# A change to a kernel

A Trainium2 kernel in Tile. Each change is traced through the code before it is run; then its result is given, and at the end why.

## The inputs

From the reference program:

~~~python
kernel_name = 'mk_cond_seq_d2_seqx_r2_9f001e'
~~~

The reference program's inputs, by name, type and shape:

~~~text
x: float32 [8, 512, 512]
cond_1024: float32 [8, 512]
mask_BxSxSx11_ik0: int32 [8, 512, 512, 11]
L0_cond_W_self: float32 [512, 1024]
L0_cond_b_self: float32 [512]
L0_cond_w_bias: float32 [11]
L0_cond_b_bias: float32 []
L0_cond_Wq: float32 [2, 512, 512]
L0_cond_bq: float32 [2, 512]
L0_cond_Wk: float32 [2, 512, 512]
L0_cond_bk: float32 [2, 512]
L0_cond_Wout: float32 [2, 16, 32, 512]
L0_cond_bout: float32 [2, 512]
L1_cond_ln_g: float32 [512]
L1_cond_ln_b: float32 [512]
L1_cond_Wg: float32 [512, 512]
L1_cond_bg: float32 [512]
L1_cond_Wb: float32 [512, 512]
L1_cond_bb: float32 [512]
L1_cond_Wqkv: float32 [1536, 512]
L1_cond_bqkv: float32 [1536]
L1_cond_Wp: float32 [512, 512]
L1_cond_bp: float32 [512]
L1_cond_W1: float32 [2048, 512]
L1_cond_b1: float32 [2048]
L1_cond_W2: float32 [512, 2048]
L1_cond_b2: float32 [512]
~~~

## The kernel

This version passes the check below.

~~~python
import math
from contextlib import ExitStack
import concourse.bass as bass
import concourse.tile as tile
from concourse import mybir
from concourse.masks import make_identity
from concourse._compat import with_exitstack
F32 = mybir.dt.float32
BF16 = mybir.dt.bfloat16
I32 = mybir.dt.int32
AF = mybir.ActivationFunctionType
ALU = mybir.AluOpType
AX = mybir.AxisListType
PSUM = bass.MemoryType.PSUM
DRAM = bass.MemoryType.DRAM
B, N, F = 8, 512, 512
P = 128
C = N // P
H = 16
DH = F // H
HG = H // 4
NG = 20
D2 = 2 * NG
HM = H * D2
KB = HM // P
L = 11
BH = B // 2
MH = BH * NG
BIG = 9000000000000000.0
EPS = 1e-05
COLS = ["bk0", "bk1", "bq0", "bq1", "bg", "bb", "ln_g", "ln_b", "b_q", "b_k"]
ROW_BP, ROW_BV, ROW_BOUT, ROW_SELF = 0, 1, 2, 4
@with_exitstack
def graph_then_self_attention(ctx: ExitStack, tc: tile.TileContext, x, cond_t, adj, w_self_t, wq, wk_t,
                              wout_t, wg_t, wb_t, wqkv_t, wp_t, cols, rows, edge, out):
    nc = tc.nc
    def blocks(ap):
        return ap.rearrange("(c p) f -> p c f", p=P)
    const = ctx.enter_context(tc.tile_pool(name="const", bufs=1))
    dram = ctx.enter_context(tc.tile_pool(name="dram", bufs=1, space=DRAM))
    ident = const.tile([P, P], F32, name="ident")
    make_identity(nc, ident)
    vec = const.tile([P, len(COLS), C], F32, name="vec")
    col = {name: vec[:, i, :] for i, name in enumerate(COLS)}
    edge_bc = const.tile([P, L + 1], F32, name="edge_bc")
    minus_half = const.tile([P, C], F32, name="minus_half")
    nc.vector.memset(minus_half, -0.5)
    gates_t = const.tile([P, 2, C, B], F32, name="gates_t")
    gates = dram.tile([B, 2, F], F32, name="gates")
    mid = dram.tile([B, N, F], F32, name="mid")
    c_d = dram.tile([B, 6, F], BF16, name="c_d")
    q_d = dram.tile([B, 3, HM], BF16, name="q_d")
    vo_d = dram.tile([B, 2, NG, F], F32, name="vo_d")
    with ExitStack() as l0:
        w0 = l0.enter_context(tc.tile_pool(name="w0", bufs=1))
        xp = l0.enter_context(tc.tile_pool(name="xp", bufs=3))
        two = l0.enter_context(tc.tile_pool(name="two", bufs=2))
        three = l0.enter_context(tc.tile_pool(name="three", bufs=3))
        pro = l0.enter_context(tc.tile_pool(name="pro", bufs=1))
        wring = l0.enter_context(tc.tile_pool(name="wring", bufs=4))
        ps = l0.enter_context(tc.tile_pool(name="ps0", bufs=4, space=PSUM))
        ps_p = l0.enter_context(tc.tile_pool(name="ps_p", bufs=2, space=PSUM))
        l0.enter_context(tc.manual_schedule())
        def bank(name):
            return ps.tile([P, 512], F32, tag="bank", name=name)
        def pair(name):
            return ps_p.tile([P, 2, 512], F32, tag="pair", name=name)
        def weight(name, src):
            t = wring.tile([P, C, F], F32, tag="w", name=name)
            nc.sync.dma_start(t, blocks(src))
            return t
        cond_sb = pro.tile([P, C, B], F32, name="cond_sb")
        nc.sync.dma_start(cond_sb, blocks(cond_t))
        x_kv = wring.tile([MH, 2, F], F32, tag="w", name="x_kv")
        for i in range(2):
            for b in range(BH):
                nc.sync.dma_start(x_kv[NG * b:NG * (b + 1), i, :], x[BH * i + b, 0:NG, :])
        wc = weight("wc", w_self_t[F:2 * F, :])
        ws = w0.tile([P, C, F], F32, name="ws")
        nc.sync.dma_start(ws, blocks(w_self_t[0:F, :]))
        nc.sync.dma_start(vec, cols.rearrange("p (k c) -> p k c", c=C))
        nc.sync.dma_start(edge_bc, edge.partition_broadcast(P))
        def room(name):
            return w0.tile([P, 3 * C * HM], F32, tag="kq3", name=name)
        early = room("early")
        cw = early[:B + 1, 0:F]
        nc.sync.dma_start(cw[B:B + 1, :], rows[ROW_SELF:ROW_SELF + 1, :])
        X = {}
        def load_x(b):
            X[b] = xp.tile([P, C, F], F32, tag="x", name=f"x_{b}")
            nc.sync.dma_start(X[b], blocks(x[b]))
        load_x(0)
        A1, WK = {}, {}
        def load_a1(half, c, i):
            a1 = pro.tile([MH, P // 2, L], I32, tag="a1", bufs=3, name=f"a1_{half}_{c}_{i}")
            at = c * P + i * (P // 2)
            for b in range(BH):
                nc.gpsimd.dma_start(a1[NG * b:NG * (b + 1)], adj[BH * half + b, 0:NG, at:at + P // 2, :])
            A1[half, c, i] = a1
        for d in range(2):
            WK[d] = weight(f"wk{d}", wk_t[d])
        ones = const.tile([1, P], F32, name="ones")
        nc.vector.memset(ones, 1.0)
        ones_b = const.tile([3, P], BF16, name="ones_b")
        nc.vector.memset(ones_b, 1.0)
        head = pro.tile([P, 4], F32, name="head")
        nc.vector.memset(head, 0.0)
        for j in range(4):
            nc.vector.memset(head[DH * j:DH * (j + 1), j:j + 1], 1.0)
        def edges(src, parts, n, mask, bias, tag):
            total = pro.tile([P, n], F32, tag=f"{tag}_total", name=f"{tag}_total") if tag == "e1" else \
                two.tile([P, n], F32, tag=f"{tag}_total", bufs=1, name=f"{tag}_total")
            nc.vector.tensor_reduce(total[:parts], src, AX.X, ALU.add)
            nc.vector.tensor_scalar(mask, total[:parts], 0.0, None, ALU.is_gt)
            prod = pro.tile([P, n, L], F32, tag=f"{tag}_prod", name=f"{tag}_prod") if tag == "e1" else \
                two.tile([P, n, L], F32, tag=f"{tag}_prod", bufs=1, name=f"{tag}_prod")
            nc.vector.tensor_tensor(prod[:parts], src, edge_bc[:parts, None, 0:L].to_broadcast([parts, n, L]), ALU.mult)
            nc.vector.tensor_reduce(total[:parts], prod[:parts], AX.X, ALU.add)
            nc.vector.tensor_scalar(bias, total[:parts], edge_bc[:parts, L:L + 1], None, ALU.add)
        mask1 = w0.tile([P, B, C, NG], F32, name="mask1")
        add1 = w0.tile([P, B, C, NG], F32, name="add1")
        def incoming(half, c):
            both = pro.tile([MH, 2, P], F32, tag="both", name=f"both_{half}_{c}")
            for i in range(2):
                load_a1(half, c, i)
            for i in range(2):
                at = slice(i * P // 2, (i + 1) * P // 2)
                edges(A1[half, c, i], MH, P // 2, both[:, 0, at], both[:, 1, at], "e1")
            pt = bank(f"pt_{half}_{c}")
            for i, dst in enumerate((mask1, add1)):
                nc.tensor.transpose(pt[:, i * P:i * P + MH], both[:, i, :], ident[:MH, :MH])
                nc.scalar.copy(dst[:, BH * half:BH * (half + 1), c, :],
                               pt[:, i * P:i * P + MH].rearrange("p (b m) -> p b m", b=BH))
        def three_terms(src, terms, rest):
            left = src
            for i in range(3):
                nc.vector.tensor_copy(terms[:, i], left)
                if i < 2:
                    nc.vector.tensor_tensor(rest, left, terms[:, i], ALU.subtract)
                    left = rest
        pcw = bank("pcw")
        for k in range(C):
            nc.tensor.matmul(pcw[:B, :], cond_sb[:, k, :], wc[:, k, :], start=(k == 0), stop=(k == C - 1))
        nc.scalar.copy(cw[:B, :], pcw[:B, :])
        c_terms = early[:B + 1, 2 * F:2 * F + 3 * F // 2].bitcast(BF16).rearrange("p (i n) -> p i n", i=3)
        three_terms(cw, c_terms, early[:B + 1, F:2 * F])
        for i in range(3):
            nc.sync.dma_start(c_d[:, i, :], c_terms[0:B, i, :])
            for b in range(B):
                nc.sync.dma_start(c_d[b:b + 1, 3 + i, :], c_terms[B:B + 1, i, :])
        c_all = early[:6, 4 * F:8 * F].bitcast(BF16).rearrange("p (b n) -> p b n", b=B)
        nc.sync.dma_start(c_all, c_d.rearrange("b i n -> i b n"))
        def live_rows(src, parts, n, dst, name):
            sums = two.tile([P, n, 1], F32, tag=f"sums{n}", name=f"sums_{name}")
            nc.vector.tensor_reduce(sums[:parts], src, AX.X, ALU.add)
            lt = two.tile([P, n, 6], F32, tag=f"lt{n}", name=f"lt_{name}")
            nc.gpsimd.memset(lt, 1.0)
            nc.vector.tensor_scalar(lt[:parts, :, 0:3], sums[:parts].to_broadcast([parts, n, 3]), 0.0, None, ALU.not_equal)
            pl = bank(f"pl_{name}")
            for c in range(n):
                nc.tensor.transpose(pl[:6, c * parts:(c + 1) * parts], lt[:parts, c, :], ident[:parts, :parts])
            nc.scalar.copy(dst, pl[:6, :n * parts])
        vtk = early[:, 8 * F:8 * F + 2 * C * MH].rearrange("p (c m) -> p c m", c=C)
        for i in range(2):
            pv = bank(f"pvk_{i}")
            for f in range(C):
                nc.tensor.transpose(pv[:, f * MH:(f + 1) * MH], x_kv[:, i, f * P:(f + 1) * P], ident[:MH, :MH])
            (nc.scalar.copy if i else nc.vector.tensor_copy)(
                vtk[:, :, i * MH:(i + 1) * MH], pv[:, :C * MH].rearrange("p (f m) -> p f m", f=C))
        live_kv = pro.tile([6, 2 * MH], BF16, name="live_kv")
        live_rows(x_kv, MH, 2, live_kv, "kv")
        VT, LIVE, SF, CR, QR = {}, {}, {}, {}, {}
        def turn_x(b, f):
            if f == 0:
                VT[b] = two.tile([P, C, N], F32, tag="vt", bufs=1, name=f"vt_{b}")
            pv = bank(f"pv_{b}_{f}")
            for c in range(C):
                nc.tensor.transpose(pv[:, c * P:(c + 1) * P], X[b][:, c, f * P:(f + 1) * P], ident)
            nc.scalar.copy(VT[b][:, f, :], pv)
        def live_of(b):
            CR[b] = two.tile([6, F], BF16, tag="c_row", name=f"c_row_{b}")
            nc.sync.dma_start(CR[b], c_d[b])
            LIVE[b] = two.tile([6, N], BF16, tag="live", name=f"live_{b}")
            live_rows(X[b], P, C, LIVE[b], f"{b}")
        def self_feat(b, f):
            if f == 0:
                SF[b] = two.tile([P, C, N], F32, tag="sf", name=f"sf_{b}")
            psf = bank(f"psf_{b}_{f}")
            cut = slice(f * P, (f + 1) * P)
            for k in range(C):
                nc.tensor.matmul(psf, ws[:, k, cut], VT[b][:, k, :], start=(k == 0), stop=False)
            nc.tensor.matmul(psf, CR[b][:, cut], LIVE[b], start=False, stop=True)
            (nc.scalar.copy if f % 2 else nc.vector.tensor_copy)(SF[b][:, f, :], psf)
        sfk = pro.tile([P, C, 2 * MH], F32, name="sfk")
        psk = [pair(f"psk_{i}") for i in range(2)]
        for f in range(C):
            o = psk[f // 2][:, f % 2, :2 * MH]
            cut = slice(f * P, (f + 1) * P)
            for k in range(C):
                nc.tensor.matmul(o, ws[:, k, cut], vtk[:, k, :], start=(k == 0), stop=False)
        for f in range(C):
            for b in range(B):
                at = slice(b * NG, (b + 1) * NG)
                nc.tensor.matmul(psk[f // 2][:, f % 2, at], c_all[:, b, f * P:(f + 1) * P], live_kv[:, at],
                                 start=False, stop=(b == B - 1))
            if f % 2:
                nc.vector.tensor_copy(sfk[:, f - 1:f + 1, :], psk[f // 2][:, :, :2 * MH])
        live_of(0)
        for f in range(C):
            turn_x(0, f)
        load_x(1)
        for f in range(C):
            self_feat(0, f)
        kt = pro.tile([P, 2, HG, 2 * MH], F32, name="kt")
        later = room("later")
        bout = later[:1, 4 * HM * 2:4 * HM * 2 + 2 * F].rearrange("p (d n) -> p d n", d=2)
        nc.sync.dma_start(bout, rows[ROW_BOUT:ROW_BOUT + 2, :].unsqueeze(0))
        nk = B * HG * D2
        kqb = later[:4, 0:nk]
        for d in range(2):
            for g2 in range(2):
                pk = pair(f"pk_{d}_{g2}")
                for g in (2 * g2, 2 * g2 + 1):
                    o = pk[:, g % 2, :2 * MH]
                    for k in range(C):
                        nc.tensor.matmul(o, WK[d][:, k, g * P:(g + 1) * P], sfk[:, k, :], start=(k == 0), stop=(k == C - 1))
                    nc.vector.tensor_scalar(kt[:, d, g, :], o, col[f"bk{d}"][:, g:g + 1], 1.0 / math.sqrt(DH), ALU.add, ALU.mult)
        for d in range(2):
            bqh = pro.tile([P, HG, 4], F32, tag="bqh", bufs=2, name=f"bqh_{d}")
            for g in range(HG):
                nc.vector.tensor_scalar(bqh[:, g, :], head, col[f"bq{d}"][:, g:g + 1], None, ALU.mult)
            pb = pair(f"pb_{d}")
            for g in range(HG):
                nc.tensor.matmul(pb[:4, g // 2, (g % 2) * 2 * MH:(g % 2 + 1) * 2 * MH], bqh[:, g, :], kt[:, d, g, :],
                                 start=True, stop=True)
            for g in range(HG):
                nc.scalar.copy(kqb.rearrange("p (b g e) -> p b g e", b=B, g=HG)[:, :, g, d * NG:(d + 1) * NG],
                               pb[:4, g // 2, (g % 2) * 2 * MH:(g % 2 + 1) * 2 * MH].rearrange("p (b m) -> p b m", b=B))
        q_terms = later[:4, 2 * nk:2 * nk + 3 * nk // 2].bitcast(BF16).rearrange("p (i n) -> p i n", i=3)
        three_terms(kqb, q_terms, later[:4, nk:2 * nk])
        for i in range(3):
            for j in range(4):
                nc.sync.dma_start(q_d[:, i].rearrange("b (g j e) -> b g j e", g=HG, j=4)[:, :, j, :].unsqueeze(0),
                                  q_terms[j:j + 1, i, :].rearrange("p (b g e) -> p b g e", b=B, g=HG))
        KQ = {}
        def keys(half):
            wq_sb = [weight(f"wq{d}_{half}", wq[d]) for d in range(2)]
            most = room(f"kq3_{half}").rearrange("p (b f e) -> p b f e", b=3, f=C)
            last = two.tile([P, C, HM], F32, tag="kq1", name=f"kq1_{half}")
            for i in range(3):
                KQ[BH * half + i] = most[:, i]
            KQ[BH * half + 3] = last
            n = 0
            for f in range(C):
                for d in range(2):
                    pq = [pair(f"pq_{half}_{f}_{d}_{i}") for i in range(2)]
                    for g in range(HG):
                        for j in range(4):
                            on = slice(DH * j, DH * (j + 1))
                            nc.tensor.matmul(pq[j // 2][:, j % 2, g * MH:(g + 1) * MH], wq_sb[d][on, g, f * P:(f + 1) * P],
                                             kt[on, d, g, half * MH:(half + 1) * MH], start=True, stop=True)
                    for j in range(4):
                        src = pq[j // 2][:, j % 2, :HG * MH].rearrange("p (g b m) -> p g b m", g=HG, b=BH)
                        n += 1
                        copy = nc.scalar.copy if n % 2 else nc.vector.tensor_copy
                        copy(most[:, :, f, :].rearrange("p b (g j e) -> p g j b e", g=HG, j=4)[:, :, j, :, d * NG:(d + 1) * NG],
                             src[:, :, 0:3, :])
                        copy(last[:, f, :].rearrange("p (g j e) -> p g j e", g=HG, j=4)[:, :, j, d * NG:(d + 1) * NG],
                             src[:, :, 3, :])
        vo = w0.tile([P, 2, KB, P], F32, name="vo")
        nc.gpsimd.memset(vo, 0.0)
        WO = {}
        def out_weights(d, half):
            if half == 0:
                WO[d] = weight(f"wo{d}", wout_t[d])
            pw = bank(f"pw_{d}_{half}")
            for k in range(C):
                nc.tensor.matmul(pw[:MH, :], sfk[:, k, half * MH:(half + 1) * MH], WO[d][:, k, :], start=(k == 0), stop=False)
            nc.tensor.matmul(pw[:MH, :], ones[:, :MH], bout[:, d, :], start=False, stop=True)
            vot = pro.tile([MH, F], F32, tag="vot", bufs=2, name=f"vot_{d}_{half}")
            nc.scalar.copy(vot, pw[:MH, :])
            for b in range(BH):
                nc.sync.dma_start(vo_d[BH * half + b, d], vot[NG * b:NG * (b + 1), :])
        def load_vo(b):
            src = vo_d[b].rearrange("d m f -> (d m) f")
            for h in range(H):
                r, end = h * D2, (h + 1) * D2
                while r < end:
                    i = r // P
                    to = min(end, (i + 1) * P)
                    at = DH * h - 96 * i
                    nc.sync.dma_start(vo[r - i * P:to - i * P, b % 2, i, at:at + DH],
                                      src[r - h * D2:to - h * D2, DH * h:DH * (h + 1)])
                    r = to
        MASK, ADD = {}, {}
        def outgoing(b):
            QR[b] = two.tile([3, HM], BF16, tag="q_row", name=f"q_row_{b}")
            nc.sync.dma_start(QR[b], q_d[b])
            m0 = two.tile([P, C, NG], F32, tag="m0", bufs=1, name=f"m0_{b}")
            s0 = two.tile([P, C, NG], F32, tag="s0", bufs=1, name=f"s0_{b}")
            for i in range(2):
                on = slice(2 * i, 2 * i + 2)
                a0 = two.tile([P, 2, NG * L], I32, tag="a0", name=f"a0_{b}_{i}")
                nc.gpsimd.dma_start(a0, adj[b, i * N // 2:(i + 1) * N // 2, 0:NG, :].rearrange("(c p) m l -> p c (m l)", p=P))
                edges(a0.rearrange("p c (m l) -> p (c m) l", l=L), P, 2 * NG,
                      m0[:, on].rearrange("p c m -> p (c m)"), s0[:, on].rearrange("p c m -> p (c m)"), "e0")
            MASK[b] = two.tile([P, C, 2, NG], F32, tag="mask", name=f"mask_{b}")
            ADD[b] = two.tile([P, C, 2, NG], F32, tag="add", name=f"add_{b}")
            for d, (m, s) in enumerate(((m0, s0), (mask1[:, b], add1[:, b]))):
                nc.gpsimd.tensor_copy(MASK[b][:, :, d, :], m)
                far = two.tile([P, C, NG], F32, tag="far", bufs=1, name=f"far_{b}_{d}")
                nc.gpsimd.tensor_scalar(far, m, 1.0, BIG, ALU.subtract, ALU.mult)
                nc.gpsimd.tensor_tensor(ADD[b][:, :, d, :], s, far, ALU.add)
        T, WT = {}, {}
        def scores0(b, c):
            cut = slice(c * P, (c + 1) * P)
            pss = pair(f"pss_{b}_{c}")
            for i in range(2):
                on = slice(i * HM // 2, (i + 1) * HM // 2)
                o = pss[:, i, :HM // 2]
                for k in range(C):
                    nc.tensor.matmul(o, SF[b][:, k, cut], KQ[b][:, k, on], start=(k == 0), stop=False)
                nc.tensor.matmul(o, ones_b, QR[b][:, on], start=False, stop=True)
            t = three.tile([P, H, D2], F32, tag="t", name=f"t_{b}_{c}")
            nh = H // 2
            for i in range(2):
                nc.vector.tensor_tensor(t[:, i * nh:(i + 1) * nh], pss[:, i, :HM // 2].rearrange("p (h e) -> p h e", h=nh),
                                        MASK[b][:, c, None].rearrange("p o d m -> p o (d m)").to_broadcast([P, nh, D2]), ALU.mult)
            nc.gpsimd.tensor_tensor(t, t, ADD[b][:, c, None].rearrange("p o d m -> p o (d m)").to_broadcast([P, H, D2]), ALU.add)
            T[b, c] = t
        def softmax0(b, c):
            t = T[b, c]
            tv = t.rearrange("p h (d m) -> p (h d) m", d=2)
            top = three.tile([P, 2 * H, 1], F32, tag="top", name=f"top_{b}_{c}")
            nc.vector.tensor_reduce(top, tv, AX.X, ALU.max)
            nc.gpsimd.tensor_tensor(tv, tv, top.to_broadcast([P, 2 * H, NG]), ALU.subtract)
            nc.scalar.activation(tv, tv, AF.Exp)
            den = three.tile([P, 2 * H, 1], F32, tag="den", name=f"den_{b}_{c}")
            nc.vector.tensor_reduce(den, tv, AX.X, ALU.add)
            nc.vector.reciprocal(den, den)
            nc.gpsimd.tensor_tensor(tv, tv, den.to_broadcast([P, 2 * H, NG]), ALU.mult)
        def turn_weights(b, c):
            flat = T[b, c].rearrange("p h e -> p (h e)")
            pt = pair(f"ptw_{b}_{c}").rearrange("p a n -> p (a n)")
            for i in range(KB):
                nc.tensor.transpose(pt[:, i * P:(i + 1) * P], flat[:, i * P:(i + 1) * P], ident)
            wt = two.tile([P, KB, P], F32, tag="wt", name=f"wt_{b}_{c}")
            nc.scalar.copy(wt, pt[:, :KB * P].rearrange("p (i n) -> p i n", i=KB))
            WT[b, c] = wt
        def result0(b, c):
            cut = slice(c * P, (c + 1) * P)
            po = bank(f"po_{b}_{c}")
            for g in range(HG):
                nc.tensor.matmul(po[:, g * P:(g + 1) * P], SF[b][:, g, cut], ident, is_transpose=True, start=(g == 0), stop=False)
            for i in range(KB):
                nc.tensor.matmul(po[:, 96 * i:96 * i + P], WT[b, c][:, i, :], vo[:, b % 2, i, :], start=False, stop=(i == KB - 1))
            nc.vector.scalar_tensor_tensor(X[b][:, c, :], po, 0.0, X[b][:, c, :], ALU.max, ALU.add)
            nc.scalar.dma_start(mid[b, c * P:(c + 1) * P, :], X[b][:, c, :])
        def gate_vectors():
            pg = bank("pg")
            for i, (src, name) in enumerate(((wg_t, "wg"), (wb_t, "wb"))):
                w = weight(name, src)
                for f in range(C):
                    at = (i * C + f) * B
                    for k in range(C):
                        nc.tensor.matmul(pg[:, at:at + B], w[:, k, f * P:(f + 1) * P], cond_sb[:, k, :],
                                         start=(k == 0), stop=(k == C - 1))
            gb = pro.tile([P, 2, C, B], F32, name="gb")
            for i, name in enumerate(("bg", "bb")):
                nc.vector.tensor_tensor(gb[:, i], pg[:, i * C * B:(i + 1) * C * B].rearrange("p (c b) -> p c b", b=B),
                                        col[name].unsqueeze(2).to_broadcast([P, C, B]), ALU.add)
            for i, name in enumerate(("ln_g", "ln_b")):
                nc.vector.tensor_tensor(gates_t[:, i], gb[:, 0], col[name].unsqueeze(2).to_broadcast([P, C, B]), ALU.mult)
            nc.vector.tensor_tensor(gates_t[:, 1], gates_t[:, 1], gb[:, 1], ALU.add)
            for i in range(2):
                pr = bank(f"pr_{i}")
                for f in range(C):
                    nc.tensor.transpose(pr[:B, f * P:(f + 1) * P], gates_t[:, i, f, :], ident)
                gate_rows = pro.tile([B, F], F32, tag="vot", bufs=2, name=f"gate_rows_{i}")
                nc.scalar.copy(gate_rows, pr[:B, :])
                nc.sync.dma_start(gates[:, i, :], gate_rows)
        for c in range(C):
            incoming(0, c)
        for d in range(2):
            for half in range(2):
                out_weights(d, half)
        keys(0)
        load_vo(0)
        outgoing(0)
        live_of(1)
        for f in range(C):
            turn_x(1, f)
        load_x(2)
        slots = [(b, c) for b in range(B) for c in range(C)]
        scores0(*slots[0])
        softmax0(*slots[0])
        scores0(*slots[1])
        for n, (b, c) in enumerate(slots):
            if n + 1 < len(slots):
                softmax0(*slots[n + 1])
            if n + 2 < len(slots):
                scores0(*slots[n + 2])
            turn_weights(b, c)
            if c < 2 and b + 1 < B:
                for f in (2 * c, 2 * c + 1):
                    self_feat(b + 1, f)
            if c >= 2 and b + 2 < B:
                for f in (2 * (c - 2), 2 * (c - 2) + 1):
                    turn_x(b + 2, f)
            result0(b, c)
            if c == 0 and b + 1 < B:
                outgoing(b + 1)
            if c == 1:
                if b + 1 < B:
                    load_vo(b + 1)
                if b + 2 < B:
                    live_of(b + 2)
            if c == C - 1 and b + 3 < B:
                load_x(b + 3)
            if b < 2 and c >= 2:
                incoming(1, 2 * b + c - 2)
            if b == 2 and c == 0:
                gate_vectors()
            if b == 3 and c == 1:
                keys(1)
    att_scale = 1.0 / math.sqrt(F)
    w1 = ctx.enter_context(tc.tile_pool(name="w1", bufs=1, reuse_waits="tile"))
    xq = ctx.enter_context(tc.tile_pool(name="xq", bufs=3, reuse_waits="tile"))
    zh = ctx.enter_context(tc.tile_pool(name="zh", bufs=1, reuse_waits="tile"))
    qkp = ctx.enter_context(tc.tile_pool(name="qkp", bufs=10, reuse_waits="tile"))
    vp = ctx.enter_context(tc.tile_pool(name="vp", bufs=2, reuse_waits="tile"))
    aop = ctx.enter_context(tc.tile_pool(name="aop", bufs=6, reuse_waits="tile"))
    gp = ctx.enter_context(tc.tile_pool(name="gp", bufs=1, reuse_waits="tile"))
    op = ctx.enter_context(tc.tile_pool(name="op", bufs=2, reuse_waits="tile"))
    ep = ctx.enter_context(tc.tile_pool(name="ep", bufs=8, reuse_waits="tile"))
    tp = ctx.enter_context(tc.tile_pool(name="tp", bufs=5, reuse_waits="tile"))
    small = ctx.enter_context(tc.tile_pool(name="small", bufs=4, reuse_waits="tile"))
    ps_s = ctx.enter_context(tc.tile_pool(name="ps_s1", bufs=2, space=PSUM))
    ps_g = ctx.enter_context(tc.tile_pool(name="ps_g1", bufs=3, space=PSUM))
    ps_a = ctx.enter_context(tc.tile_pool(name="ps_a1", bufs=1, space=PSUM))
    def bank(name):
        return ps_g.tile([P, 512], F32, tag="bank", name=name)
    wqkv = [w1.tile([P, C, F], F32, tag=f"wqkv{i}", name=f"wqkv{i}") for i in range(3)]
    for i in range(3):
        nc.sync.dma_start(wqkv[i], blocks(wqkv_t[i]))
    wp = w1.tile([P, C, F], F32, name="wp")
    nc.sync.dma_start(wp, blocks(wp_t))
    row_bc = w1.tile([P, 2, F], F32, name="row_bc")
    nc.sync.dma_start(row_bc, rows[0:2, :].partition_broadcast(P))
    def statistics(src, n, name):
        mv = small.tile([P, n, 2], F32, tag=f"mv{n}", name=f"mv_{name}")
        for i in range(n):
            st = small.tile([P, 6], F32, tag="st", name=f"st_{name}_{i}")
            nc.vector.bn_stats(st, src[:, i, :])
            nc.vector.bn_aggr(mv[:, i, :], st)
        rstd = small.tile([P, n], F32, tag=f"rstd{n}", name=f"rstd_{name}")
        nc.vector.tensor_scalar(rstd, mv[:, :, 1], EPS, None, ALU.add)
        nc.gpsimd.tensor_tensor(rstd, rstd, minus_half[:, :n], ALU.pow)
        return mv, rstd
    X, Z, HT, Q, K, V, AO, GATE = {}, {}, {}, {}, {}, {}, {}, {}
    def fetch(b):
        X[b] = xq.tile([P, C, F], F32, tag="xq", name=f"xq_{b}")
        nc.sync.dma_start(X[b], blocks(mid[b]))
    def norm(b):
        mv, rstd = statistics(X[b], C, f"{b}")
        Z[b] = zh.tile([P, C, F], F32, tag="z", name=f"z_{b}")
        for c in range(C):
            nc.vector.tensor_scalar(Z[b][:, c, :], X[b][:, c, :], mv[:, c, 0:1], rstd[:, c:c + 1], ALU.subtract, ALU.mult)
        nc.gpsimd.tensor_tensor(X[b], X[b], row_bc[:, ROW_BP:ROW_BP + 1, :].to_broadcast([P, C, F]), ALU.add)
    def turn(b, f):
        if f == 0:
            HT[b] = zh.tile([P, C, N], F32, tag="ht", name=f"ht_{b}")
        pz = bank(f"pz_{b}_{f}")
        for c in range(C):
            nc.tensor.transpose(pz[:, c * P:(c + 1) * P], Z[b][:, c, f * P:(f + 1) * P], ident)
        nc.scalar.activation(HT[b][:, f, :], pz, AF.Identity, bias=gates_t[:, 1, f, b:b + 1], scale=gates_t[:, 0, f, b:b + 1])
    class Group:
        def __init__(self, name, stationary, moving, after):
            self.name, self.stationary, self.moving, self.after = name, stationary, moving, after
        def half(self, n):
            if n == 0:
                self.out = bank(self.name)
            for k in (2 * n, 2 * n + 1):
                nc.tensor.matmul(self.out, self.stationary(k), self.moving(k), start=(k == 0), stop=(k == C - 1))
            if n == 1:
                self.after(self.out)
    def q_or_k(b, i, f):
        def after(out):
            dst = qkp.tile([P, N], F32, tag="qk", name=f"{'qk'[i]}_{b}_{f}")
            nc.scalar.activation(dst, out, AF.Identity, bias=col["b_q" if i == 0 else "b_k"][:, f:f + 1])
            (Q, K)[i][b, f] = dst
        return Group(f"pqk_{b}_{i}_{f}", lambda k: wqkv[i][:, k, f * P:(f + 1) * P], lambda k: HT[b][:, k, :], after)
    def value(b, c):
        def after(out):
            if c == 0:
                V[b] = vp.tile([P, C, F], F32, tag="v", name=f"v_{b}")
            nc.vector.tensor_tensor(V[b][:, c, :], out, row_bc[:, ROW_BV, :], ALU.add)
        return Group(f"pv1_{b}_{c}", lambda k: HT[b][:, k, c * P:(c + 1) * P], lambda k: wqkv[2][:, k, :], after)
    def project(b, c):
        def after(out):
            if c == 0:
                GATE[b] = gp.tile([P, 2, F], F32, tag="gate", name=f"gate_{b}")
                nc.sync.dma_start(GATE[b], gates[b].partition_broadcast(P))
            gate = GATE[b]
            h1 = X[b][:, c, :]
            nc.vector.tensor_tensor(h1, out, h1, ALU.add)
            mv1, rstd1 = statistics(X[b][:, c:c + 1, :], 1, f"{b}_{c}")
            o = op.tile([P, F], F32, tag="o", name=f"o_{b}_{c}")
            nc.vector.scalar_tensor_tensor(o, h1, mv1[:, 0, 0:1], gate[:, 0, :], ALU.subtract, ALU.mult)
            nc.vector.scalar_tensor_tensor(o, o, rstd1[:, 0:1], h1, ALU.mult, ALU.add)
            nc.gpsimd.tensor_tensor(o, o, gate[:, 1, :], ALU.add)
            nc.sync.dma_start(out_rows(b, c), o)
        return Group(f"ppj_{b}_{c}", lambda k: AO[b, k][:, c * P:(c + 1) * P], lambda k: wp[:, k, :], after)
    def out_rows(b, c):
        return out[b, c * P:(c + 1) * P, :]
    steps = [(b, g, c) for b in range(B) for g in range(HG) for c in range(C)]
    S, E, ET, DEN, PAO = {}, {}, {}, {}, {}
    def scores(n):
        b, g, c = steps[n]
        S[n] = [ps_s.tile([P, 2, N], F32, tag="s", name=f"s_{n}_{pair}") for pair in range(2)]
        for j in range(4):
            on = slice(DH * j, DH * (j + 1))
            nc.tensor.matmul(S[n][j // 2][:, j % 2, :], Q[b, g][on, c * P:(c + 1) * P], K[b, g][on, :], start=True, stop=True)
    TOP = {}
    def tops(n):
        TOP[n] = small.tile([P, 4], F32, tag="top", name=f"top_{n}")
        DEN[n] = small.tile([P, 4], F32, tag="den", name=f"den_{n}")
        for pair in range(2):
            nc.vector.tensor_reduce(TOP[n][:, 2 * pair:2 * pair + 2], S[n][pair], AX.X, ALU.max, negate=True)
    def exps(n):
        E[n] = []
        for j in range(4):
            e = ep.tile([P, N], F32, tag="e", name=f"e_{n}_{j}")
            nc.scalar.activation(e, S[n][j // 2][:, j % 2, :], AF.Exp, bias=TOP[n][:, j:j + 1], accum_out=DEN[n][:, j:j + 1])
            E[n].append(e)
    def normalize(n, pair):
        at = slice(2 * pair, 2 * pair + 2)
        nc.vector.reciprocal(DEN[n][:, at], DEN[n][:, at])
        for j in (2 * pair, 2 * pair + 1):
            nc.gpsimd.tensor_scalar(E[n][j], E[n][j], DEN[n][:, j:j + 1], att_scale, ALU.mult, ALU.mult)
    def turn_probs(n, j):
        pt = bank(f"pt1_{n}_{j}")
        for k in range(C):
            nc.tensor.transpose(pt[:, k * P:(k + 1) * P], E[n][j][:, k * P:(k + 1) * P], ident)
        return pt
    def take_probs(n, j, pt):
        et = tp.tile([P, C, P], F32, tag="et", name=f"et_{n}_{j}")
        if j < 2:
            nc.scalar.copy(et, pt.rearrange("p (k n) -> p k n", k=C))
        else:
            nc.vector.tensor_copy(et, pt.rearrange("p (k n) -> p k n", k=C))
        ET[n, j] = et
    def weigh(n):
        b, g, c = steps[n]
        if c == 0:
            PAO[b, g] = ps_a.tile([P, 512], F32, tag="pao", name=f"pao_{b}_{g}")
        for k in range(C):
            for j in range(4):
                h = 4 * g + j
                nc.tensor.matmul(PAO[b, g][DH * j:DH * (j + 1), c * P:(c + 1) * P], V[b][:, k, DH * h:DH * (h + 1)],
                                 ET[n, j][:, k, :], start=(k == 0), stop=(k == C - 1))
        if c == C - 1:
            AO[b, g] = aop.tile([P, N], F32, tag="ao", name=f"ao_{b}_{g}")
            nc.scalar.copy(AO[b, g], PAO[b, g])
    def work(b):
        first = [project(b - 1, c) for c in range(C)] if b > 0 else []
        then = []
        if b + 1 < B:
            then = [q_or_k(b + 1, 0, 0), q_or_k(b + 1, 1, 0)] + [value(b + 1, c) for c in range(C)]
            then += [q_or_k(b + 1, i, f) for f in range(1, C) for i in range(2)]
        return first, then
    with tc.manual_schedule():
        fetch(0)
        fetch(1)
        norm(0)
        for f in range(C):
            turn(0, f)
        for group in [q_or_k(0, 0, 0), q_or_k(0, 1, 0)] + [value(0, c) for c in range(C)] \
                + [q_or_k(0, i, 1) for i in range(2)]:
            group.half(0)
            group.half(1)
        left = [q_or_k(0, i, f) for f in range(2, C) for i in range(2)]
        scores(0)
        tops(0)
        exps(0)
        for pair in range(2):
            normalize(0, pair)
        for n, (b, g, c) in enumerate(steps):
            at = n % 16
            if at == 0:
                first, then = work(b)
                if b == 0:
                    first = left
            group = first[at] if at < len(first) else None
            if at >= 4 and 16 - at <= len(then):
                group = then[len(then) - (16 - at)]
            more = n + 1 < len(steps)
            if more:
                scores(n + 1)
                tops(n + 1)
            pts = [turn_probs(n, 0), turn_probs(n, 1)]
            take_probs(n, 0, pts[0])
            take_probs(n, 1, pts[1])
            if more:
                exps(n + 1)
            if group:
                group.half(0)
            pts = [turn_probs(n, 2), turn_probs(n, 3)]
            take_probs(n, 2, pts[0])
            if more:
                normalize(n + 1, 0)
            take_probs(n, 3, pts[1])
            if more:
                normalize(n + 1, 1)
            if group:
                group.half(1)
            weigh(n)
            if at == 8 and b + 2 < B:
                fetch(b + 2)
            if at == 0 and b + 1 < B:
                norm(b + 1)
            if at in (2, 3) and b + 1 < B:
                for f in {2: range(0, 2), 3: range(2, C)}[at] if b > 0 else {2: (), 3: range(C)}[at]:
                    turn(b + 1, f)
        for c in range(C):
            group = project(B - 1, c)
            group.half(0)
            group.half(1)
def kernel(**inputs):
    import numpy as np
    import concourse.bacc as bacc
    from concourse.bass_utils import run_bass_kernel_spmd
    a = {k: np.asarray(v) for k, v in inputs.items()}
    def columns(v):
        return v.reshape(C, P).T
    bqkv = a["L1_cond_bqkv"].reshape(F, 3)
    vectors = {
        "bg": a["L1_cond_bg"], "bb": a["L1_cond_bb"],
        "ln_g": a["L1_cond_ln_g"], "ln_b": a["L1_cond_ln_b"], "b_q": bqkv[:, 0], "b_k": bqkv[:, 1],
    }
    for d in range(2):
        vectors[f"bk{d}"] = a["L0_cond_bk"][d]
        vectors[f"bq{d}"] = a["L0_cond_bq"][d]
    arrays = {
        "x": a["x"],
        "cond_t": a["cond_1024"].T,
        "adj": a["mask_BxSxSx11_ik0"],
        "w_self_t": a["L0_cond_W_self"].T,
        "wq": a["L0_cond_Wq"],
        "wk_t": a["L0_cond_Wk"].transpose(0, 2, 1),
        "wout_t": a["L0_cond_Wout"].reshape(2, F, F).transpose(0, 2, 1),
        "wg_t": a["L1_cond_Wg"].T,
        "wb_t": a["L1_cond_Wb"].T,
        "wqkv_t": a["L1_cond_Wqkv"].reshape(F, 3, F).transpose(1, 2, 0),
        "wp_t": a["L1_cond_Wp"].T,
        "cols": np.concatenate([columns(vectors[name]) for name in COLS], axis=1),
        "rows": np.concatenate([a["L1_cond_bp"][None], bqkv[:, 2][None], a["L0_cond_bout"], a["L0_cond_b_self"][None]], axis=0),
        "edge": np.concatenate([a["L0_cond_w_bias"], a["L0_cond_b_bias"].reshape(1)]),
    }
    nc = bacc.Bacc("TRN2", target_bir_lowering=False, num_devices=1)
    given, args = {}, []
    for name, v in arrays.items():
        v = np.ascontiguousarray(v)
        given[f"in_{name}"] = v
        args.append(nc.dram_tensor(f"in_{name}", v.shape, mybir.dt.from_np(v.dtype), kind="ExternalInput").ap())
    args.append(nc.dram_tensor("out", (B, N, F), F32, kind="ExternalOutput").ap())
    with tile.TileContext(nc) as tc:
        graph_then_self_attention(tc, *args)
    r = run_bass_kernel_spmd(nc, [given], core_ids=[0])
    return r.results[0]["out"]
~~~

## The check

Each version is built for the chip and then run in the instruction-level simulator with its race detector on. The run must end, and the outputs must be finite and agree with the reference within bounds. A version can fail by a data race, a semaphore race, a deadlock, NaN or inf, wrong values, a read of memory that it has not written, or a refusal by the build. The simulator fills memory that was never written with NaN and refuses most reads of bytes that still belong to an earlier tile. Tile gives a tile its slot at its first write; tiles of one tag take their slots in the order in which the code first writes them, while other ready work may be reordered; a deadlock over slots is found when the kernel is built. The race detector takes semaphore waits and drains, with what follows from them, as order. Queue order serves between TensorE's matmuls and transposes, except in the row-tile case below; on another engine it does not order a compute instruction's write after an earlier compute instruction's read, whatever the distance. It also counts as data races, when nothing orders them, two engines on one PSUM bank and 32-partition quadrant, reads included; two matmuls from different row tiles of one tiling mode into one bank and quadrant; and two Pool instructions in which different Q7 cores both read or both write the same 16 partitions, the cores being counted from each operand's start partition. A wait on an engine's compute instruction covers its earlier compute instructions. Most reads of SBUF or PSUM bytes last written under another tensor's name are refused, padding included.

## Change 1, to the kernel above

~~~diff
--- before.py
+++ after.py
@@ -92,13 +92,15 @@
         load_x(0)
         A1, WK = {}, {}
         def load_a1(half, c, i):
-            a1 = pro.tile([MH, P // 2, L], I32, tag="a1", bufs=3, name=f"a1_{half}_{c}_{i}")
+            a1 = pro.tile([MH, P // 2, L], I32, tag="a1", bufs=4, name=f"a1_{half}_{c}_{i}")
             at = c * P + i * (P // 2)
             for b in range(BH):
                 nc.gpsimd.dma_start(a1[NG * b:NG * (b + 1)], adj[BH * half + b, 0:NG, at:at + P // 2, :])
             A1[half, c, i] = a1
         for d in range(2):
             WK[d] = weight(f"wk{d}", wk_t[d])
+        for n in range(C):
+            load_a1(0, n // 2, n % 2)
         ones = const.tile([1, P], F32, name="ones")
         nc.vector.memset(ones, 1.0)
         ones_b = const.tile([3, P], BF16, name="ones_b")
@@ -119,13 +121,14 @@
             nc.vector.tensor_scalar(bias, total[:parts], edge_bc[:parts, L:L + 1], None, ALU.add)
         mask1 = w0.tile([P, B, C, NG], F32, name="mask1")
         add1 = w0.tile([P, B, C, NG], F32, name="add1")
-        def incoming(half, c):
-            both = pro.tile([MH, 2, P], F32, tag="both", name=f"both_{half}_{c}")
-            for i in range(2):
-                load_a1(half, c, i)
+        BOTH = {}
+        def incoming_edges(half, c):
+            both = BOTH[half, c] = pro.tile([MH, 2, P], F32, tag="both", bufs=2, name=f"both_{half}_{c}")
             for i in range(2):
                 at = slice(i * P // 2, (i + 1) * P // 2)
                 edges(A1[half, c, i], MH, P // 2, both[:, 0, at], both[:, 1, at], "e1")
+        def incoming(half, c):
+            both = BOTH[half, c]
             pt = bank(f"pt_{half}_{c}")
             for i, dst in enumerate((mask1, add1)):
                 nc.tensor.transpose(pt[:, i * P:i * P + MH], both[:, i, :], ident[:MH, :MH])
@@ -144,18 +147,21 @@
         nc.scalar.copy(cw[:B, :], pcw[:B, :])
         c_terms = early[:B + 1, 2 * F:2 * F + 3 * F // 2].bitcast(BF16).rearrange("p (i n) -> p i n", i=3)
         three_terms(cw, c_terms, early[:B + 1, F:2 * F])
-        for i in range(3):
-            nc.sync.dma_start(c_d[:, i, :], c_terms[0:B, i, :])
-            for b in range(B):
-                nc.sync.dma_start(c_d[b:b + 1, 3 + i, :], c_terms[B:B + 1, i, :])
+        nc.scalar.dma_start(c_d[:, 0:3, :], c_terms[0:B])
+        nc.scalar.dma_start(c_d[:, 3:6, :].rearrange("b i n -> b (i n)").unsqueeze(0),
+                            c_terms[B:B + 1].rearrange("p i n -> p (i n)").unsqueeze(1).to_broadcast([1, B, 3 * F]))
         c_all = early[:6, 4 * F:8 * F].bitcast(BF16).rearrange("p (b n) -> p b n", b=B)
-        nc.sync.dma_start(c_all, c_d.rearrange("b i n -> i b n"))
-        def live_rows(src, parts, n, dst, name):
+        nc.scalar.dma_start(c_all, c_d.rearrange("b i n -> i b n"))
+        LT = {}
+        def live_sums(src, parts, n, name):
             sums = two.tile([P, n, 1], F32, tag=f"sums{n}", name=f"sums_{name}")
             nc.vector.tensor_reduce(sums[:parts], src, AX.X, ALU.add)
             lt = two.tile([P, n, 6], F32, tag=f"lt{n}", name=f"lt_{name}")
             nc.gpsimd.memset(lt, 1.0)
             nc.vector.tensor_scalar(lt[:parts, :, 0:3], sums[:parts].to_broadcast([parts, n, 3]), 0.0, None, ALU.not_equal)
+            LT[name] = lt
+        def live_rows(parts, n, dst, name):
+            lt = LT[name]
             pl = bank(f"pl_{name}")
             for c in range(n):
                 nc.tensor.transpose(pl[:6, c * parts:(c + 1) * parts], lt[:parts, c, :], ident[:parts, :parts])
@@ -168,7 +174,6 @@
             (nc.scalar.copy if i else nc.vector.tensor_copy)(
                 vtk[:, :, i * MH:(i + 1) * MH], pv[:, :C * MH].rearrange("p (f m) -> p f m", f=C))
         live_kv = pro.tile([6, 2 * MH], BF16, name="live_kv")
-        live_rows(x_kv, MH, 2, live_kv, "kv")
         VT, LIVE, SF, CR, QR = {}, {}, {}, {}, {}
         def turn_x(b, f):
             if f == 0:
@@ -181,7 +186,7 @@
             CR[b] = two.tile([6, F], BF16, tag="c_row", name=f"c_row_{b}")
             nc.sync.dma_start(CR[b], c_d[b])
             LIVE[b] = two.tile([6, N], BF16, tag="live", name=f"live_{b}")
-            live_rows(X[b], P, C, LIVE[b], f"{b}")
+            live_rows(P, C, LIVE[b], f"{b}")
         def self_feat(b, f):
             if f == 0:
                 SF[b] = two.tile([P, C, N], F32, tag="sf", name=f"sf_{b}")
@@ -191,6 +196,9 @@
                 nc.tensor.matmul(psf, ws[:, k, cut], VT[b][:, k, :], start=(k == 0), stop=False)
             nc.tensor.matmul(psf, CR[b][:, cut], LIVE[b], start=False, stop=True)
             (nc.scalar.copy if f % 2 else nc.vector.tensor_copy)(SF[b][:, f, :], psf)
+        live_sums(x_kv, MH, 2, "kv")
+        live_sums(X[0], P, C, "0")
+        WO = {d: weight(f"wo{d}", wout_t[d]) for d in range(2)}
         sfk = pro.tile([P, C, 2 * MH], F32, name="sfk")
         psk = [pair(f"psk_{i}") for i in range(2)]
         for f in range(C):
@@ -199,18 +207,17 @@
             for k in range(C):
                 nc.tensor.matmul(o, ws[:, k, cut], vtk[:, k, :], start=(k == 0), stop=False)
         for f in range(C):
+            turn_x(0, f)
+        live_rows(MH, 2, live_kv, "kv")
+        live_of(0)
+        incoming_edges(0, 0)
+        for f in range(C):
             for b in range(B):
                 at = slice(b * NG, (b + 1) * NG)
                 nc.tensor.matmul(psk[f // 2][:, f % 2, at], c_all[:, b, f * P:(f + 1) * P], live_kv[:, at],
                                  start=False, stop=(b == B - 1))
             if f % 2:
-                nc.vector.tensor_copy(sfk[:, f - 1:f + 1, :], psk[f // 2][:, :, :2 * MH])
-        live_of(0)
-        for f in range(C):
-            turn_x(0, f)
-        load_x(1)
-        for f in range(C):
-            self_feat(0, f)
+                nc.scalar.copy(sfk[:, f - 1:f + 1, :], psk[f // 2][:, :, :2 * MH])
         kt = pro.tile([P, 2, HG, 2 * MH], F32, name="kt")
         later = room("later")
         bout = later[:1, 4 * HM * 2:4 * HM * 2 + 2 * F].rearrange("p (d n) -> p d n", d=2)
@@ -225,6 +232,9 @@
                     for k in range(C):
                         nc.tensor.matmul(o, WK[d][:, k, g * P:(g + 1) * P], sfk[:, k, :], start=(k == 0), stop=(k == C - 1))
                     nc.vector.tensor_scalar(kt[:, d, g, :], o, col[f"bk{d}"][:, g:g + 1], 1.0 / math.sqrt(DH), ALU.add, ALU.mult)
+        WQ = {(d, 0): weight(f"wq{d}_0", wq[d]) for d in range(2)}
+        for b in (1, 2):
+            load_x(b)
         for d in range(2):
             bqh = pro.tile([P, HG, 4], F32, tag="bqh", bufs=2, name=f"bqh_{d}")
             for g in range(HG):
@@ -233,18 +243,21 @@
             for g in range(HG):
                 nc.tensor.matmul(pb[:4, g // 2, (g % 2) * 2 * MH:(g % 2 + 1) * 2 * MH], bqh[:, g, :], kt[:, d, g, :],
                                  start=True, stop=True)
+            self_feat(0, 2 * d)
             for g in range(HG):
                 nc.scalar.copy(kqb.rearrange("p (b g e) -> p b g e", b=B, g=HG)[:, :, g, d * NG:(d + 1) * NG],
                                pb[:4, g // 2, (g % 2) * 2 * MH:(g % 2 + 1) * 2 * MH].rearrange("p (b m) -> p b m", b=B))
         q_terms = later[:4, 2 * nk:2 * nk + 3 * nk // 2].bitcast(BF16).rearrange("p (i n) -> p i n", i=3)
         three_terms(kqb, q_terms, later[:4, nk:2 * nk])
+        for f in (1, 3):
+            self_feat(0, f)
         for i in range(3):
             for j in range(4):
-                nc.sync.dma_start(q_d[:, i].rearrange("b (g j e) -> b g j e", g=HG, j=4)[:, :, j, :].unsqueeze(0),
+                nc.scalar.dma_start(q_d[:, i].rearrange("b (g j e) -> b g j e", g=HG, j=4)[:, :, j, :].unsqueeze(0),
                                   q_terms[j:j + 1, i, :].rearrange("p (b g e) -> p b g e", b=B, g=HG))
         KQ = {}
         def keys(half):
-            wq_sb = [weight(f"wq{d}_{half}", wq[d]) for d in range(2)]
+            wq_sb = [WQ[d, half] for d in range(2)]
             most = room(f"kq3_{half}").rearrange("p (b f e) -> p b f e", b=3, f=C)
             last = two.tile([P, C, HM], F32, tag="kq1", name=f"kq1_{half}")
             for i in range(3):
@@ -269,10 +282,7 @@
                              src[:, :, 3, :])
         vo = w0.tile([P, 2, KB, P], F32, name="vo")
         nc.gpsimd.memset(vo, 0.0)
-        WO = {}
         def out_weights(d, half):
-            if half == 0:
-                WO[d] = weight(f"wo{d}", wout_t[d])
             pw = bank(f"pw_{d}_{half}")
             for k in range(C):
                 nc.tensor.matmul(pw[:MH, :], sfk[:, k, half * MH:(half + 1) * MH], WO[d][:, k, :], start=(k == 0), stop=False)
@@ -280,7 +290,7 @@
             vot = pro.tile([MH, F], F32, tag="vot", bufs=2, name=f"vot_{d}_{half}")
             nc.scalar.copy(vot, pw[:MH, :])
             for b in range(BH):
-                nc.sync.dma_start(vo_d[BH * half + b, d], vot[NG * b:NG * (b + 1), :])
+                nc.scalar.dma_start(vo_d[BH * half + b, d], vot[NG * b:NG * (b + 1), :])
         def load_vo(b):
             src = vo_d[b].rearrange("d m f -> (d m) f")
             for h in range(H):
@@ -379,18 +389,25 @@
                 gate_rows = pro.tile([B, F], F32, tag="vot", bufs=2, name=f"gate_rows_{i}")
                 nc.scalar.copy(gate_rows, pr[:B, :])
                 nc.sync.dma_start(gates[:, i, :], gate_rows)
-        for c in range(C):
-            incoming(0, c)
         for d in range(2):
             for half in range(2):
                 out_weights(d, half)
+        incoming_edges(0, 1)
+        for n in range(C, 2 * C):
+            load_a1(0, n // 2, n % 2)
         keys(0)
+        for f in range(C):
+            turn_x(1, f)
+        for c in (0, 1):
+            incoming(0, c)
+        for c in (2, 3):
+            incoming_edges(0, c)
+        live_sums(X[1], P, C, "1")
+        for c in (2, 3):
+            incoming(0, c)
         load_vo(0)
         outgoing(0)
         live_of(1)
-        for f in range(C):
-            turn_x(1, f)
-        load_x(2)
         slots = [(b, c) for b in range(B) for c in range(C)]
         scores0(*slots[0])
         softmax0(*slots[0])
@@ -407,6 +424,8 @@
             if c >= 2 and b + 2 < B:
                 for f in (2 * (c - 2), 2 * (c - 2) + 1):
                     turn_x(b + 2, f)
+                if c == 2:
+                    live_of(b + 2)
             result0(b, c)
             if c == 0 and b + 1 < B:
                 outgoing(b + 1)
@@ -414,13 +433,20 @@
                 if b + 1 < B:
                     load_vo(b + 1)
                 if b + 2 < B:
-                    live_of(b + 2)
+                    live_sums(X[b + 2], P, C, f"{b + 2}")
             if c == C - 1 and b + 3 < B:
                 load_x(b + 3)
-            if b < 2 and c >= 2:
-                incoming(1, 2 * b + c - 2)
+            if b < 2:
+                if c % 2 == 0:
+                    for i in range(2):
+                        load_a1(1, 2 * b + c // 2, i)
+                else:
+                    incoming_edges(1, 2 * b + c // 2)
+            if 1 <= b <= 2 and c % 2 == 0:
+                incoming(1, 2 * (b - 1) + c // 2)
             if b == 2 and c == 0:
                 gate_vectors()
+                WQ.update({(d, 1): weight(f"wq{d}_1", wq[d]) for d in range(2)})
             if b == 3 and c == 1:
                 keys(1)
     att_scale = 1.0 / math.sqrt(F)
~~~

### Trace

1. The hunks in order.
 - `a1` goes from `bufs=3` to 4, and four `load_a1` calls move up, after the `wk` loads.
 - `incoming` splits into `incoming_edges` (Vector writes `both`, now `bufs=2`) and `incoming` (transposes, copies into `mask1`/`add1`).
 - The `c_d` writes become two Activation-queue DMAs, one with a broadcast source; the `c_all` load moves to that queue.
 - `live_rows` splits into `live_sums` (tags `sums{n}`, `lt{n}`) and `live_rows`.
 - `WO` is loaded before `psk`; `turn_x(0)`, `live_rows` and `live_of(0)` move between the two `psk` loops; the `sfk` copy moves to ScalarE.
 - `WQ` loads and `load_x(1)`, `load_x(2)` follow the `pk` loops; `self_feat(0, f)` is spread over the bias part.
 - The `q_d` and `vo_d` DMAs move to the Activation queue.
 - The prologue and slot loop are reordered: `live_of(b+2)` at c = 2, `live_sums` at c = 1, `load_a1`/`incoming_edges`/`incoming` staggered, `WQ[d, 1]` loaded at b = 2.

2. Does SBUF still hold it? Bytes per partition, small tiles padded to 32.
 - `const`: 512+160+64+32+256+512+256 = 1792.
 - `w0`: 8192+30720+2560+2560+5120 = 49152. `xp`: 24576. `wring`: 32768.
 - `two`: e0 1920, sums/lt 448, vt 8192, c_row 2048, live 2048, sf 16384, kq1 20480, q_row 2560, m0+s0 640, a0 3520, mask+add 2560, far 320, wt 5120: 66240.
 - `three`: 7680+384+384 = 8448.
 - `pro`: cond 128, a1 4·2816 = 11264, head 32, e1 256+2816, both 2048, live_kv 320, sfk 2560, kt 5120, bqh 128, vot 4096, gb 256: 29024.
 - The total is 212000. The Trainium skill's SBUF page leaves about 208 KiB, 212992, after the descriptor scratch. It fits with under 1,000 bytes over, a thin margin.

3. Are the new `c_d` DMAs legal and equal? The first has destination [8, 3, 512] and source `c_terms[0:B]`, the same shape in bf16. The second has destination rows 3:6 merged to 1536 elements, [1, 8, 1536], and source partition 8 as [1, 1, 1536] broadcast to 8. The merge is contiguous on both sides. The destination names each element once and only the source repeats, which the skill's DMA page permits. Every `c_d[b, 3+i]` receives `c_terms[B, i]` as before. `c_d` is a pool tile, so the reads by `c_all` and `CR[b]` get completion waits across the two queues.

4. Can the Activation queue stall for ever there? `c_d` waits for `three_terms` on Vector, which needs the ScalarE copy of `pcw` issued before it. `c_all` then waits for the two DMAs. Nothing it waits for sits later on ScalarE. The `q_d` DMAs wait for the second `three_terms`, whose inputs are earlier ScalarE copies; the odd `self_feat` copies precede them too. No cycle.

5. The `w` ring of four slots. First writes run x_kv, wc, wk0, wk1, wo0, wo1, wq0_0, wq1_0, wg, wb, wq0_1, wq1_1. wo0 and wo1 need the slots of x_kv and wc: the `pvk` transposes, `live_sums(x_kv, ...)` and the `pcw` matmuls all stand above the `WO` line. wq0_0 and wq1_0 come after the `pk` loops, the last readers of `WK`. wg and wb come at b = 2, long after `out_weights`; wq*_1 then take the slots last read in `keys(0)`. Every release precedes its claimant.

6. Room `kq3`, one slot: early, later, kq3_0, kq3_1. The first write of `later` is the `bout` DMA, after the second `psk` loop, which holds the last reads of `c_all`; `vtk` was read in the first. The matmuls need `live_kv` and `c_all`, neither behind `bout` on SP. `keys(0)` follows all four `out_weights` and the `q_terms` DMAs.

7. PSUM: 4 banks plus 2 pairs of 2 banks is 8. `psk_0` and `psk_1` stay open while `turn_x` and `live_rows` run; those use only `bank`. Could their start flags clear `psk`'s written bits? Each f owns a whole bank and the interleaved outputs are in other banks, so no. `pk_0_0` takes psk_0's slot only after the ScalarE copy. `self_feat(0, 2*d)` uses `bank` while `pb` is open, again a different bank.

8. `a1` with four slots. Loads (0,0,0), (0,0,1), (0,1,0), (0,1,1) fill it. Both edge calls for c = 0 and 1 precede the four loads for c = 2 and 3, and those are read before b=0,c=0 loads (1,0,*). Middle trip: b=1,c=0 loads (1,2,*), read at c=1; last: b=1,c=2 loads (1,3,*), read at c=3. No load waits for an unissued reader.

9. `both` with two slots. (0,0) and (0,1) are transposed before (0,2) and (0,3) are written. Then (1,0) is written at b0c1, (1,1) at b0c3; (1,0) is read at b1c0, (1,2) written at b1c1; (1,1) read at b1c2, (1,3) written at b1c3; the last two are read at b2c0 and b2c2. `outgoing(4)` comes at b3c0, with `mask1` complete. `outgoing(0)` follows `incoming(0, 0..3)`.

10. `LT` names and slots. "kv" and "0" are written before their rows, "1" before `live_of(1)`. In the loop, c=1 writes LT[b+2] and c=2 reads it. X[2] is loaded in the prologue; X[b+3] at c=3 follows `result0(b, 3)`, and all three x slots are owned as before. Last trip: b = 5 handles "7"; b = 6 is skipped by both conditions. CR and LIVE of b+2 replace those of b, last read in `self_feat(b)` a block earlier.

11. Moved reads. `VT[1]` takes the one vt slot after `self_feat(0, 3)`. `SF[0]` is created at d=0 with f=0, then f = 2, 1, 3 fill it before `scores0`. `CR[0]` and `LIVE[0]` exist before. `vo_d` is written by the Activation queue and read by SP in `load_vo(0)`, with a tracked DRAM dependence. `WQ[d, 1]` is set at b2c0, before `keys(1)` at b3c1. ScalarE reads PSUM into SBUF for `sfk`, which is legal.

12. Forecast: no fault emerges. The riskiest new access is the broadcast store into `c_d` read by `c_all`, closed by the distinct destination elements and the tracked tile dependence. The residual doubt is the thin space margin.

Verdict before the run: it passes the check (chance of passing: 88 in 100).

### Result

The version passed the check.

## Why change 1 passed

A near version deadlocked:

~~~text
DeadlockException: Deadlock detected!
Tile pq_0_0_1_0_499 (needed by I-501, InstMatmult from kernel.py::273) is waiting for a slot of tag 'pair' of pool 'ps_p' (bufs=2); all of that tag's slots are held by pq_0_0_0_0_473, pq_0_0_0_1_474.
Tile kq3_0_471 (needed by I-491, InstTensorCopy from kernel.py::279) is waiting for a slot of tag 'kq3' of pool 'w0' (bufs=1); all of that tag's slots are held by later_306.
If the tiles on a line above must be live at the same time, raise bufs= for their tag or give some of them another tag.
  line 693, in kernel: with tile.TileContext(nc) as tc:
~~~

From that version to this one:

~~~diff
--- before.py
+++ after.py
@@ -199,5 +199,5 @@
         live_sums(x_kv, MH, 2, "kv")
         live_sums(X[0], P, C, "0")
-        WQ = {(d, 0): weight(f"wq{d}_0", wq[d]) for d in range(2)}
+        WO = {d: weight(f"wo{d}", wout_t[d]) for d in range(2)}
         sfk = pro.tile([P, C, 2 * MH], F32, name="sfk")
         psk = [pair(f"psk_{i}") for i in range(2)]
@@ -233,7 +233,7 @@
                         nc.tensor.matmul(o, WK[d][:, k, g * P:(g + 1) * P], sfk[:, k, :], start=(k == 0), stop=(k == C - 1))
                     nc.vector.tensor_scalar(kt[:, d, g, :], o, col[f"bk{d}"][:, g:g + 1], 1.0 / math.sqrt(DH), ALU.add, ALU.mult)
-        load_x(1)
-        WO = {d: weight(f"wo{d}", wout_t[d]) for d in range(2)}
-        load_x(2)
+        WQ = {(d, 0): weight(f"wq{d}_0", wq[d]) for d in range(2)}
+        for b in (1, 2):
+            load_x(b)
         for d in range(2):
             bqh = pro.tile([P, HG, 4], F32, tag="bqh", bufs=2, name=f"bqh_{d}")
@@ -390,4 +390,7 @@
                 nc.scalar.copy(gate_rows, pr[:B, :])
                 nc.sync.dma_start(gates[:, i, :], gate_rows)
+        for d in range(2):
+            for half in range(2):
+                out_weights(d, half)
         incoming_edges(0, 1)
         for n in range(C, 2 * C):
@@ -400,7 +403,4 @@
         for c in (2, 3):
             incoming_edges(0, c)
-        for d in range(2):
-            for half in range(2):
-                out_weights(d, half)
         live_sums(X[1], P, C, "1")
         for c in (2, 3):
~~~

The easiest place to break is tag `kq3`, which has one slot (`w0` has `bufs=1`). `later` holds `bout`, and every `out_weights` call reads it with `nc.tensor.matmul(pw[:MH, :], ones[:, :MH], bout[:, d, :], ...)`. `keys(0)` then claims the slot with its first write into the tile from `room(f"kq3_{half}")`. In the passing version all four `out_weights` calls stand just before `incoming_edges(0, 1)` and `keys(0)`, so the last reader of `later` is issued before its successor's first write.

The near version put those calls after `keys(0)`. Its message prints the result:
- `kq3_0_471` waits for the slot held by `later_306`.
- `pq_0_0_1_0_499` waits for a pair held by `pq_0_0_0_0_473` and `pq_0_0_0_1_474`, which are released only after copies that write into `kq3_0` and, for batch 3, `kq1`.

Under `manual_schedule` the TensorE reads of `bout` come behind the blocked `pq` matmul, so the circle closes. That last link follows from the code order; the message names the slots and holders only. The rule is in the message: a first write waits until the tag's slot is released.

The exchanged order of `WO` and `WQ` appears in neither message line. In the passing version each `w` slot's last reader is issued before the load that reuses it.

On a chip. No chip run of this version is shown, and a pass in the simulator leaves that open.

The trace in hindsight. Step 6 decided it: "`keys(0)` follows all four `out_weights` and the `q_terms` DMAs", which is exactly the order that the near version lacked. Step 12 ranked the broadcast store into `c_d` as riskiest, though the one-slot `kq3` hand-over was the place that broke nearby. The recount of step 2 gives 212000 bytes against about 208 KiB, and the pass settles that the build found room. It also settles, for the simulator, the store and reload of `c_d`.

To carry over. When calls are reordered under `manual_schedule` around a tag with one slot, list every access, read or write, of each view of the old tile, such as the reads of `bout` inside `later`, and check that all are issued before the next tile's first write.
